# A change to a kernel

A Trainium2 kernel in Tile. Each change is traced through the code before it is run; then its result is given, and at the end why.

## The inputs

From the reference program:

~~~python
kernel_name = 'mk_adj_preln_d2_adj_256_1b63d0'
def setup_inputs(seed: int = 0):
    np.random.seed(seed)
    _w = jnp.asarray
    def _rec_inputs():
        import jax
        import jax.numpy as jnp
        _gk = jax.random.key(seed)
        x = -0.000929 + 1 * jax.random.normal(jax.random.fold_in(_gk, 1), (16, 1024, 256), jnp.float32)
        _w = (1.0 + jnp.arange(1024, dtype=jnp.float32)) ** -0.5
        _w = _w / _w.mean()
        _pij = jnp.clip(0.03125 * _w[:, None] * _w[None, :], 0.0, 1.0)
        _a = jax.random.uniform(jax.random.fold_in(_gk, 2), (16, 1024, 1024)) < _pij
        adj = _a.astype(jnp.int32)
        return x, adj
    x, adj = _rec_inputs()
    def _L0_gnn_setup():
        import jax, jax.numpy as jnp
        import numpy as np
        B, N, E, H = (2, 2048, 256, 4)
        DK = E // H
        key = jax.random.key(seed)
        ks = jax.random.split(key, 7)
        xav = lambda k, shape, fan_in, fan_out: jax.random.uniform(k, shape, minval=-1.0, maxval=1.0, dtype=jnp.float32) * np.sqrt(6.0 / (fan_in + fan_out))
        return {'node_embeddings': jax.random.normal(ks[0], (B, N, E), dtype=jnp.float32), 'adjacency_matrices': jax.random.randint(ks[1], (B, N, N), 0, 2, dtype=jnp.int32), 'Wq': xav(ks[2], (H, E, DK), E, DK), 'Wk': xav(ks[3], (H, E, DK), E, DK), 'Wv': xav(ks[4], (H, E, DK), E, DK), 'Wo': xav(ks[5], (E, E), E, E), 'bo': jnp.zeros((E,), dtype=jnp.float32)}
    _L0_gnn_all = _L0_gnn_setup()
    _L0_gnn_in = {k: v for k, v in _L0_gnn_all.items() if k in ('Wq', 'Wk', 'Wv', 'Wo', 'bo', )}
    del _L0_gnn_all
    def _L1_gnn_setup():
        import math
        import jax, jax.numpy as jnp
        import numpy as np
        B, N, E, H = (1, 4096, 256, 8)
        D = E // H
        key = jax.random.key(seed)
        ks = jax.random.split(key, 10)
        s = 1.0 / math.sqrt(E)
        return {'x': jax.random.normal(ks[0], (B, N, E), dtype=jnp.float32), 'adjacency': jax.random.randint(ks[1], (B, N, N), 0, 2, dtype=jnp.int32), 'Wq': jax.random.normal(ks[2], (E, E), dtype=jnp.float32) * s, 'bq': jnp.zeros((E,), dtype=jnp.float32), 'Wk': jax.random.normal(ks[3], (E, E), dtype=jnp.float32) * s, 'bk': jnp.zeros((E,), dtype=jnp.float32), 'Wv': jax.random.normal(ks[4], (E, E), dtype=jnp.float32) * s, 'bv': jnp.zeros((E,), dtype=jnp.float32), 'Wo': jax.random.normal(ks[5], (E, E), dtype=jnp.float32) * s, 'bo': jnp.zeros((E,), dtype=jnp.float32)}
    _L1_gnn_all = _L1_gnn_setup()
    _L1_gnn_in = {k: v for k, v in _L1_gnn_all.items() if k in ('Wq', 'bq', 'Wk', 'bk', 'Wv', 'bv', 'Wo', 'bo', )}
    del _L1_gnn_all
    return {
        "x": x,
        "adj": adj,
        "L0_gnn_Wq": _L0_gnn_in["Wq"],
        "L0_gnn_Wk": _L0_gnn_in["Wk"],
        "L0_gnn_Wv": _L0_gnn_in["Wv"],
        "L0_gnn_Wo": _L0_gnn_in["Wo"],
        "L0_gnn_bo": _L0_gnn_in["bo"],
        "L1_gnn_Wq": _L1_gnn_in["Wq"],
        "L1_gnn_bq": _L1_gnn_in["bq"],
        "L1_gnn_Wk": _L1_gnn_in["Wk"],
        "L1_gnn_bk": _L1_gnn_in["bk"],
        "L1_gnn_Wv": _L1_gnn_in["Wv"],
        "L1_gnn_bv": _L1_gnn_in["bv"],
        "L1_gnn_Wo": _L1_gnn_in["Wo"],
        "L1_gnn_bo": _L1_gnn_in["bo"],
    }
~~~

## The kernel

This version passes the check below. Parts that the changes do not touch are left out, as marked.

~~~python
import math
from contextlib import ExitStack
import concourse.bass as bass
import concourse.tile as tile
from concourse import mybir
from concourse.bass import ts
from concourse.masks import make_identity
from concourse._compat import with_exitstack
F32 = mybir.dt.float32
BF16 = mybir.dt.bfloat16
I32 = mybir.dt.int32
F8 = mybir.dt.float8e4
AF = mybir.ActivationFunctionType
ALU = mybir.AluOpType
PSUM = bass.MemoryType.PSUM
P = 128
EPS = 1e-5
HEADS = (4, 8)
LEAD = 2
SUM_MIN, SUM_MAX = 1e-15, 1e15
BIG = 1e20
MASKED = 1e30
MIN_INIT = 1e28
class Weights:
    pass
def load_weights(nc, const, a):
    w = Weights()
    def mat(src, name):
        t = const.tile([P, 2, 256], F32, tag=name, name=name)
        nc.scalar.dma_start(t, src.rearrange("(c p) f -> p c f", p=P))
        return t
    def row(src, name):
        t = const.tile([P, 256], F32, tag=name, name=name)
        nc.scalar.dma_start(t, src.partition_broadcast(P))
        return t
    def col(src, name):
        t = const.tile([P, 2], F32, tag=name, name=name)
        nc.scalar.dma_start(t, src.rearrange("(c p) -> p c", p=P))
        return t
    w.k, w.q, w.v, w.o = [], [], [], []
    for layer in range(2):
        for kind, mats in (("k", w.k), ("q", w.q), ("v", w.v), ("o", w.o)):
            mats.append(mat(a[f"w{kind}{layer}"], f"w{kind}{layer}"))
    w.bo = [row(a["bo0"], "bo0"), row(a["bo1"], "bo1")]
    w.bq = col(a["bq1"], "bq1")
    w.bk = col(a["bk1"], "bk1")
    w.bv = col(a["bv1"], "bv1")
    w.ident = const.tile([P, P], F32, tag="ident", name="ident")
    make_identity(nc, w.ident)
    w.identb = const.tile([P, P], BF16, tag="identb", name="identb")
    make_identity(nc, w.identb)
    w.ones = const.tile([P, 64], F32, tag="ones", name="ones")
    nc.gpsimd.memset(w.ones, 1.0)
    w.mhalf = const.tile([P, 4], F32, tag="mhalf", name="mhalf")
    nc.gpsimd.memset(w.mhalf, -0.5)
    return w
def fast_program(ctx, tc, a, w, chk):
    nc = tc.nc
    x, adj, out = a["x"], a["adj"], a["out"]
# ... lines 60 to 66 stand in the diff
    pp = ctx.enter_context(tc.tile_pool(name="pp", bufs=2))
    small = ctx.enter_context(tc.tile_pool(name="small", bufs=4))
    ps_s = ctx.enter_context(tc.tile_pool(name="ps_s", bufs=3, space=PSUM))
    ps_o = ctx.enter_context(tc.tile_pool(name="ps_o", bufs=1, space=PSUM))
    dram = ctx.enter_context(
        tc.tile_pool(name="dram", bufs=4, space=bass.MemoryType.DRAM)
    )
    nc.vector.memset(chk, 1.0)
    def psum_pair(name):
        return ps_s.tile([P, 2, 512], F32, tag="ps_s", name=name)
    bo = [w.bo[0]]
    def load_x(b):
        t = xp.tile([P, NT, E], F32, tag="x", name=f"x_{b}")
        for g in range(2):
            nc.sync.dma_start(
                t[:, ts(g, NT // 2), :],
                x[b, ts(g, N // 2), :].rearrange("(t p) e -> p t e", p=P),
            )
        return t
# ... lines 86 to 94 stand in the diff
                self.loaded += 1
        def turn(self):
            t = self.turned
            src = self.src.pop(t)
            pt = psum_pair(f"pm_{self.b}_{t}").bitcast(BF16)[:, 0, :].rearrange(
                "p (k q) -> p k q", q=P
            )
            for k in range(NT):
                nc.tensor.transpose(pt[:, k, :], src[:, ts(k, P)], w.identb)
            nc.scalar.activation(
# ... lines 105 to 123 stand in the diff
                self.mv[half] = small.tile([P, 4, 2], F32, tag="mv", name=f"mv_{n}")
            mv = self.mv[half]
            for i in tiles:
# ... lines 127 to 153 stand in the diff
            self.hT[half] = actp.tile([P, 2, 512], F32, tag="hT", name=f"hT_{self.n}_{half}")
            pt = psum_pair(f"ph_{self.n}_{half}")
            for c in range(2):
                for i in range(4):
# ... lines 158 to 163 stand in the diff
                for c in range(2):
                    nc.tensor.matmul(
                        pq[:, m, :], wt[self.layer][:, c, ts(m, P)], self.hT[half][:, c, :],
                        start=(c == 0), stop=(c == 1),
                    )
            to = dst[:, :, ts(half, 512)]
            if self.layer == 0:
                if is_q:
                    nc.vector.tensor_copy(to, pq)
                else:
                    nc.scalar.copy(to, pq)
            else:
                for m in range(2):
                    if is_q:
                        nc.vector.tensor_scalar_add(to[:, m, :], pq[:, m, :], w.bq[:, m : m + 1])
                    else:
                        nc.scalar.activation(
                            to[:, m, :], pq[:, m, :], AF.Identity, bias=w.bk[:, m : m + 1]
                        )
        def k(self, half):
            self.kq(half, False)
        def q(self, half):
            self.kq(half, True)
        def values(self, half):
            pv = psum_pair(f"pv_{self.n}_{half}").rearrange("p a (t e) -> p (a t) e", e=E)
            for i in range(4):
                for c in range(2):
                    nc.tensor.matmul(
                        pv[:, i, :], self.hT[half][:, c, ts(i, P)], w.v[self.layer][:, c, :],
                        start=(c == 0), stop=(c == 1),
                    )
            nc.scalar.copy(self.v[:, ts(half, 4), :], pv)
# ... lines 196 to 209 stand in the diff
                st = Step()
                st.gr, st.j, st.n, st.last = self, j, f"{self.n}_{j}", j == n_j - 1
                yield st
        def count(self, p, start, stop):
            if start:
                self.s = ps_o.tile([P, 512], F32, tag="pz", name=f"pz_{self.n}")
            for r in range(self.per):
                nc.tensor.matmul(
                    self.s[r * self.D : (r + 1) * self.D, :], w.ones[:, : self.D], p[:, r, :],
                    start=start, stop=stop,
                )
        def copy_out(self):
            self.ob = work.tile([P, 512], F32, tag="o", name=f"o_{self.n}")
            nc.scalar.copy(self.ob, self.o)
        def lanes(self, t):
            return t.rearrange("r (c f) -> (r c) f", f=self.n_f)
        def spread(self):
            s = work.tile([P, 512], F32, tag="s", bufs=1, name=f"s_{self.n}")
            nc.scalar.copy(s, self.s)
            sd = dram.tile([self.per, 512], F32, tag=f"sd{self.layer}", name=f"sd_{self.n}")
            nc.sync.dma_start(sd, s.rearrange("(r d) q -> r d q", d=self.D)[:, 0, :])
            self.sn = small.tile([P, self.n_f], F32, tag="sn", name=f"sn_{self.n}")
            nc.sync.dma_start(self.sn, self.lanes(sd))
        def invert(self):
            vn = small.tile([P, self.n_f], F32, tag="vn", name=f"vn_{self.n}")
            nc.vector.reciprocal(vn, self.sn)
            vd = dram.tile([self.per, 512], F32, tag=f"vd{self.layer}", name=f"vd_{self.n}")
            nc.sync.dma_start(self.lanes(vd), vn)
            self.inv = work.tile([P, 512], F32, tag="inv", bufs=1, name=f"inv_{self.n}")
            for r in range(self.per):
                nc.sync.dma_start(
                    self.inv[r * self.D : (r + 1) * self.D, :], vd[r].partition_broadcast(self.D)
                )
        def test(self):
            c = chk[:, : self.n_f]
            for bound, op in ((SUM_MIN, ALU.is_ge), (SUM_MAX, ALU.is_le)):
                ok = small.tile([P, self.n_f], F32, tag="ok", name=f"ok_{self.n}_{op.name}")
# ... lines 247 to 267 stand in the diff
        D = gr.D
        st.ps = [psum_pair(f"ps_{st.n}_{i}") for i in range(2)]
        st.blocks = []
        for i in range(4):
            r, kt = (i, st.j) if gr.layer else (i % 2, 2 * st.j + i // 2)
            st.blocks.append((r, kt))
            nc.tensor.matmul(
                st.ps[i // 2][:, i % 2, :],
                gr.inp.kT[r * D : (r + 1) * D, gr.g, ts(kt, P)],
                gr.inp.qT[r * D : (r + 1) * D, gr.g, ts(gr.qh, 512)],
                start=True, stop=True,
            )
    def exponentials(st, between):
        gr = st.gr
        odd = st.j % 2
        st.p = pp.tile([P, 4, 512], F32, tag=f"p{odd}", bufs=2 if odd else 3, name=f"p_{st.n}")
        for i in range(2):
            half = st.p[:, ts(i, 2), :]
# ... lines 286 to 292 stand in the diff
            if i == 0:
                between()
    def weigh(st):
        gr = st.gr
        D = gr.D
        if st.j == 0:
            gr.o = ps_o.tile([P, 512], F32, tag="po", name=f"po_{gr.n}")
        for i, (r, kt) in enumerate(st.blocks):
            h = gr.g * gr.per + r
            nc.tensor.matmul(
                gr.o[r * D : (r + 1) * D, :], gr.inp.v[:, kt, h * D : (h + 1) * D],
                st.p[:, i, :], start=(kt == 0), stop=(kt == NT - 1),
            )
    def add_tiles(st):
        gr = st.gr
        t = work.tile([P, 2, 512], F32, tag="t", bufs=3, name=f"t_{st.n}")
        engine = nc.vector if st.j else nc.gpsimd
        engine.tensor_add(t, st.p[:, 0:2, :], st.p[:, 2:4, :])
# ... lines 311 to 360 stand in the diff
                    copy()
# ... lines 362 to 434 stand in the diff
        inp.add_bias(half)
    for half in range(QH):
        inp.turn(half)
        inp.k(half)
# ... lines 439 to 446 stand in the diff
            pb, w.bv[:, c : c + 1].to_broadcast([P, P]), w.o[1][:, c, :],
            start=(c == 0), stop=(c == 1),
        )
# ... lines 450 to 505 stand in the diff
    ps = ctx.enter_context(tc.tile_pool(name="vps", bufs=1, space=PSUM))
    row = work.tile([P, 1], F32, tag="row", name="row")
    nc.vector.tensor_reduce(row, chk, mybir.AxisListType.X, ALU.min)
    tot = ps.tile([1, 1], F32, tag="tot", name="tot")
    nc.tensor.matmul(tot, row, w.ones[:, 0:1], start=True, stop=True)
    bad = work.tile([1, 1], I32, tag="bad", name="bad")
    nc.vector.tensor_scalar(bad, tot, -1.0, float(P), op0=ALU.mult, op1=ALU.add)
    return bad
def careful_program(ctx, tc, a, w):
    nc = tc.nc
    x, adj, out = a["x"], a["adj"], a["out"]
    B, N, E = x.shape
    NT = N // P
    actp = ctx.enter_context(tc.tile_pool(name="cact", bufs=1))
    bv = actp.tile([P, E], F32, tag="bv", name="c_bv")
    nc.sync.dma_start(bv, a["bv1"].partition_broadcast(P))
    work = ctx.enter_context(tc.tile_pool(name="cwork", bufs=2))
    small = ctx.enter_context(tc.tile_pool(name="csmall", bufs=4))
    ps_s = ctx.enter_context(tc.tile_pool(name="cps_s", bufs=2, space=PSUM))
    ps_t = ctx.enter_context(tc.tile_pool(name="cps_t", bufs=2, space=PSUM))
    ps_o = ctx.enter_context(tc.tile_pool(name="cps_o", bufs=1, space=PSUM))
    def layer_of(b, layer, xt):
        H = HEADS[layer]
        D = E // H
        per = P // D
        scale = 1.0 / math.sqrt(D)
        hT = actp.tile([P, 2, N], F32, tag="hT", name=f"c_hT_{layer}")
        qT = actp.tile([P, 2, N], F32, tag="qT", name=f"c_qT_{layer}")
        kT = actp.tile([P, 2, N], F32, tag="kT", name=f"c_kT_{layer}")
        v = actp.tile([P, NT, E], F32, tag="v", name=f"c_v_{layer}")
        for t in range(NT):
            n = f"c_{layer}_{t}"
            stats = small.tile([P, nc.vector.BN_STATS_DIM], F32, tag="stats", name=f"st_{n}")
            nc.vector.bn_stats(stats, xt[:, t, :])
            mv = small.tile([P, 2], F32, tag="mv", name=f"mv_{n}")
            nc.vector.bn_aggr(mv, stats)
            ve = small.tile([P, 1], F32, tag="ve", name=f"ve_{n}")
            nc.vector.tensor_scalar_add(ve, mv[:, 1:2], EPS)
            rstd = small.tile([P, 1], F32, tag="rstd", name=f"rstd_{n}")
            nc.gpsimd.tensor_tensor(rstd, ve, w.mhalf[:, 0:1], ALU.pow)
            hn = work.tile([P, E], F32, tag="hn", name=f"hn_{n}")
            nc.vector.tensor_scalar(
                hn, xt[:, t, :], mv[:, 0:1], rstd, op0=ALU.subtract, op1=ALU.mult
            )
            pt = ps_t.tile([P, 2, P], F32, tag="t", name=f"pht_{n}")
            for c in range(2):
                nc.tensor.transpose(pt[:, c, :], hn[:, ts(c, P)], w.ident)
            nc.vector.tensor_scalar_max(hT[:, :, ts(t, P)], pt, 0.0)
        for t in range(NT):
            pv = ps_t.tile([P, E], F32, tag="t", name=f"c_pv_{layer}_{t}")
            for c in range(2):
                nc.tensor.matmul(
                    pv, hT[:, c, ts(t, P)], w.v[layer][:, c, :], start=(c == 0), stop=(c == 1)
                )
            if layer == 0:
                nc.scalar.copy(v[:, t, :], pv)
            else:
                nc.vector.tensor_add(v[:, t, :], pv, bv)
        for half in range(N // 512):
            for m in range(2):
                for wt, dst in ((w.k[layer], kT), (w.q[layer], qT)):
                    is_q = dst is qT
                    pq = ps_t.tile(
                        [P, 512], F32, tag="t", name=f"c_pq_{layer}_{half}_{m}_{int(is_q)}"
                    )
                    for c in range(2):
                        nc.tensor.matmul(
                            pq, wt[:, c, ts(m, P)], hT[:, c, ts(half, 512)],
                            start=(c == 0), stop=(c == 1),
                        )
                    to = dst[:, m, ts(half, 512)]
                    if layer == 0:
                        nc.vector.tensor_scalar_mul(to, pq, -1.0 if is_q else 1.0)
                    elif is_q:
                        nc.vector.tensor_scalar(
                            to, pq, w.bq[:, m : m + 1], -1.0, op0=ALU.add, op1=ALU.mult
                        )
                    else:
                        nc.vector.tensor_scalar_add(to, pq, w.bk[:, m : m + 1])
        for t in range(NT):
            n = f"c_{layer}_{t}"
            ad = work.tile([P, N], I32, tag="ad", name=f"ad_{n}")
            nc.sync.dma_start(ad, adj[b, ts(t, P), :])
            mask = work.tile([P, N], F32, tag="mask", name=f"mask_{n}")
            nc.gpsimd.tensor_scalar(
                mask, ad, 0.0, MASKED,
# ... lines 592 to 596 left out
            for h in range(H):
                c, r0 = h // per, (h % per) * D
                s = ps_s.tile([P, N], F32, tag="s", name=f"ps_{n}_{h}")
                for half in range(N // 512):
                    nc.tensor.matmul(
                        s[:, ts(half, 512)], qT[r0 : r0 + D, c, ts(t, P)],
                        kT[r0 : r0 + D, c, ts(half, 512)], start=True, stop=True,
                    )
                sm = work.tile([P, N], F32, tag="sm", name=f"sm_{n}_{h}")
                nc.vector.tensor_tensor_reduce(
                    out=sm, in0=s, in1=mask, scale=scale, scalar=MIN_INIT,
                    op0=ALU.add, op1=ALU.min, accum_out=low[:, h : h + 1],
                )
                p = work.tile([P, N], F32, tag="p", name=f"p_{n}_{h}")
# ... lines 611 to 614 left out
                for q in range(2):
                    pt = ps_t.tile([P, 4, P], F32, tag="t", name=f"ppt_{n}_{h}_{q}")
                    for k in range(4):
                        nc.tensor.transpose(pt[:, k, :], p[:, ts(4 * q + k, P)], w.ident)
                    sb = work.tile([P, 4, P], F32, tag="pT", name=f"pT_{n}_{h}_{q}")
                    nc.vector.tensor_copy(sb, pt)
                    for k in range(4):
                        kt = 4 * q + k
                        nc.tensor.matmul(
                            o[:, h, :], sb[:, k, :], v[:, kt, h * D : (h + 1) * D],
                            start=(kt == 0), stop=(kt == NT - 1),
                        )
            inv = small.tile([P, H], F32, tag="inv", name=f"inv_{n}")
            nc.vector.reciprocal(inv, tot)
            cat = work.tile([P, E], F32, tag="cat", name=f"cat_{n}")
            nc.vector.tensor_tensor(
                cat.rearrange("p (h d) -> p h d", h=H), o,
                inv.unsqueeze(2).to_broadcast([P, H, D]), ALU.mult,
            )
            pt = ps_t.tile([P, 2, P], F32, tag="t", name=f"pct_{n}")
            for c in range(2):
                nc.tensor.transpose(pt[:, c, :], cat[:, ts(c, P)], w.ident)
            catT = work.tile([P, 2, P], F32, tag="catT", name=f"catT_{n}")
            nc.vector.tensor_copy(catT, pt)
            py = ps_t.tile([P, E], F32, tag="t", name=f"py_{n}")
            for c in range(2):
                nc.tensor.matmul(
                    py, catT[:, c, :], w.o[layer][:, c, :], start=(c == 0), stop=(c == 1)
                )
            y = work.tile([P, E], F32, tag="y", name=f"y_{n}")
            nc.vector.tensor_add(y, py, w.bo[layer])
            nc.vector.tensor_add(xt[:, t, :], xt[:, t, :], y)
    with tc.For_i(0, B, 1) as b:
        xt = actp.tile([P, NT, E], F32, tag="x", name="c_x")
        nc.sync.dma_start(xt, x[b, :, :].rearrange("(t p) e -> p t e", p=P))
        for layer in range(2):
            layer_of(b, layer, xt)
        nc.sync.dma_start(out[b, :, :].rearrange("(t p) e -> p t e", p=P), xt)
@with_exitstack
def kernel_body(
    ctx: ExitStack,
# ... lines 656 to 672 left out
):
# ... lines 674 to 678 left out
    B = x.shape[0]
    const = ctx.enter_context(tc.tile_pool(name="const", bufs=1))
# ... lines 681 to 684 left out
    bad = verdict(ctx, tc, w, chk)
# ... lines 686 to 690 left out
def kernel(**inputs):
# ... lines 692 to 696 left out
    def given(name):
        return _np.asarray(inputs[name])
# ... lines 699 to 718 left out
    arrays, args = {}, []
    for name, a in laid.items():
        a = _np.ascontiguousarray(a)
        arrays[f"in_{name}_dram"] = a
        args.append(
# ... lines 724 to 728 left out
    args.append(
# ... lines 730 to 733 left out
    with _tile.TileContext(nc) as tc:
        kernel_body(tc, *args)
    r = _run(nc, [arrays], core_ids=[0])
    return r.results[0]["out_0_dram"]
~~~

## The check

Each version is built for the chip and then run in the instruction-level simulator with its race detector on. The run must end, and the outputs must be finite and agree with the reference within bounds. A version can fail by a data race, a semaphore race, a deadlock, NaN or inf, wrong values, a read of memory that it has not written, or a refusal by the build. The simulator fills memory that was never written with NaN and refuses most reads of bytes that still belong to an earlier tile. Tile gives a tile its slot at its first write; tiles of one tag take their slots in the order in which the code first writes them, while other ready work may be reordered; a deadlock over slots is found when the kernel is built.

## Change 1, to the kernel above

~~~diff
--- before.py
+++ after.py
@@ -60,7 +60,7 @@
     B, N, E = x.shape
     NT = N // P
     QH = N // 512
-    xp = ctx.enter_context(tc.tile_pool(name="xp", bufs=2))
+    xp = ctx.enter_context(tc.tile_pool(name="xp", bufs=3))
     adjp = ctx.enter_context(tc.tile_pool(name="adjp", bufs=3))
     actp = ctx.enter_context(tc.tile_pool(name="actp", bufs=2))
     work = ctx.enter_context(tc.tile_pool(name="work", bufs=2))
@@ -86,9 +86,10 @@
     class Mask:
         def __init__(self, b):
             self.b, self.src, self.loaded, self.turned = b, {}, 0, 0
-            self.m = actp.tile([P, NT, N], F8, tag="mask", name=f"mask_{b}")
         def load(self):
             t = self.loaded
+            if t == 0:
+                self.m = actp.tile([P, NT, N], F8, tag="mask", bufs=3, name=f"mask_{self.b}")
             if t < NT:
                 self.src[t] = adjp.tile([P, N], BF16, tag="adj", name=f"adj_{self.b}_{t}")
                 nc.gpsimd.dma_start(self.src[t], adj[self.b, ts(t, P), :])
@@ -105,19 +106,15 @@
                 self.m[:, :, ts(t, P)], pt, AF.Identity, bias=w.mhalf[:, 0:1], saturate=False
             )
             self.turned += 1
+            self.load()
         def second(self):
             nc.vector.tensor_scalar(
                 self.m, self.m, -0.5, 0.5, op0=ALU.not_equal, op1=ALU.subtract, saturate=False
             )
     class Inputs:
-        def __init__(self, b, layer, xt):
-            n = f"{b}_{layer}"
-            self.b, self.layer, self.x, self.n = b, layer, xt, n
-            self.hn, self.hT = {}, {}
-            self.qT = actp.tile([P, 2, N], F32, tag="qT", name=f"qT_{n}")
-            self.kT = actp.tile([P, 2, N], F32, tag="kT", name=f"kT_{n}")
-            self.v = actp.tile([P, NT, E], F32, tag="v", name=f"v_{n}")
-            self.mv, self.rstd = {}, {}
+        def __init__(self, b, layer):
+            self.b, self.layer, self.n = b, layer, f"{b}_{layer}"
+            self.hn, self.hT, self.mv, self.rstd = {}, {}, {}, {}
         def stats(self, half, tiles=range(4)):
             n = f"{self.n}_{half}"
             if 0 in tiles:
@@ -127,27 +124,27 @@
                 stats = small.tile(
                     [P, nc.vector.BN_STATS_DIM], F32, tag="stats", name=f"st_{n}_{i}"
                 )
-                nc.vector.bn_stats(stats, self.x[:, 4 * half + i, :])
+                nc.vector.bn_stats(stats, xs[self.b][:, 4 * half + i, :])
                 nc.vector.bn_aggr(mv[:, i, :], stats)
             if 3 in tiles:
                 ve = small.tile([P, 4], F32, tag="ve", name=f"ve_{n}")
-                nc.vector.tensor_scalar_add(ve, mv[:, :, 1], EPS)
+                nc.gpsimd.tensor_scalar_add(ve, mv[:, :, 1], EPS)
                 self.rstd[half] = small.tile([P, 4], F32, tag="rstd", name=f"rstd_{n}")
                 nc.gpsimd.tensor_tensor(self.rstd[half], ve, w.mhalf, ALU.pow)
-        def norm(self, half, tiles=range(4), engine=nc.vector):
+        def norm(self, half, tiles=range(4)):
             n = f"{self.n}_{half}"
             if 0 in tiles:
                 self.hn[half] = work.tile([P, 4, E], F32, tag="hn", name=f"hn_{n}")
             for i in tiles:
-                engine.tensor_scalar(
-                    self.hn[half][:, i, :], self.x[:, 4 * half + i, :],
+                nc.gpsimd.tensor_scalar(
+                    self.hn[half][:, i, :], xs[self.b][:, 4 * half + i, :],
                     self.mv[half][:, i, 0:1], self.rstd[half][:, i : i + 1],
                     op0=ALU.subtract, op1=ALU.mult,
                 )
         def add_bias(self, half):
-            xs = self.x[:, ts(half, 4), :]
+            rows = xs[self.b][:, ts(half, 4), :]
             nc.gpsimd.tensor_add(
-                xs, xs, bo[self.layer].unsqueeze(1).to_broadcast([P, 4, E])
+                rows, rows, bo[self.layer].unsqueeze(1).to_broadcast([P, 4, E])
             )
         def turn(self, half):
             hn = self.hn.pop(half)
@@ -158,6 +155,10 @@
                     nc.tensor.transpose(pt[:, c, ts(i, P)], hn[:, i, ts(c, P)], w.ident)
             nc.scalar.activation(self.hT[half], pt, AF.Relu)
         def kq(self, half, is_q):
+            if half == 0 and not is_q:
+                self.qT = actp.tile([P, 2, N], F32, tag="qT", name=f"qT_{self.n}")
+                self.kT = actp.tile([P, 2, N], F32, tag="kT", name=f"kT_{self.n}")
+                self.v = actp.tile([P, NT, E], F32, tag="v", name=f"v_{self.n}")
             wt, dst = (w.q, self.qT) if is_q else (w.k, self.kT)
             pq = psum_pair(f"pq_{self.n}_{half}_{int(is_q)}")
             for m in range(2):
@@ -196,14 +197,15 @@
     class Step:
         pass
     class Group:
-        def __init__(self, inp, mask, qh, g, cat):
-            self.inp, self.m, self.qh, self.g, self.cat = inp, mask.m, qh, g, cat
+        def __init__(self, inp, mask, qh, g, half):
+            self.inp, self.mask, self.qh, self.g, self.half = inp, mask, qh, g, half
             self.layer = inp.layer
             self.D = E // HEADS[self.layer]
             self.per = P // self.D
             self.scale = 1.0 / math.sqrt(self.D)
             self.n = f"{inp.n}_{qh}_{g}"
             self.n_f = self.per * 512 // P
+            self.hurry = False
         def steps(self):
             n_j = NT if self.layer else NT // 2
             for j in range(n_j):
@@ -247,21 +249,23 @@
                 nc.gpsimd.tensor_scalar(ok, self.sn, bound, 1.0, op0=op, op1=ALU.mult)
                 nc.gpsimd.tensor_mul(c, c, ok)
         def normalize(self):
-            nc.gpsimd.tensor_mul(self.cat[:, self.g, :], self.ob, self.inv)
+            if self.g == 0:
+                self.half.cat = work.tile([P, 2, 512], F32, tag="cat", name=f"cat_{self.n}")
+            nc.gpsimd.tensor_mul(self.half.cat[:, self.g, :], self.ob, self.inv)
         def end_half(self):
             inp, qh = self.inp, self.qh
             py = psum_pair(f"py_{self.n}").rearrange("p a (t e) -> p (a t) e", e=E)
             for i in range(4):
                 for c in range(2):
                     nc.tensor.matmul(
-                        py[:, i, :], self.cat[:, c, ts(i, P)], w.o[self.layer][:, c, :],
+                        py[:, i, :], self.half.cat[:, c, ts(i, P)], w.o[self.layer][:, c, :],
                         start=(c == 0), stop=(c == 1),
                     )
-            xs = inp.x[:, ts(qh, 4), :]
-            nc.vector.tensor_add(xs, py, xs)
+            rows = xs[inp.b][:, ts(qh, 4), :]
+            nc.vector.tensor_add(rows, py, rows)
             if self.layer:
                 nc.sync.dma_start(
-                    out[inp.b, ts(qh, 512), :].rearrange("(t p) e -> p t e", p=P), xs
+                    out[inp.b, ts(qh, 512), :].rearrange("(t p) e -> p t e", p=P), rows
                 )
     def scores(st):
         gr = st.gr
@@ -286,7 +290,7 @@
             kt = st.blocks[2 * i][1]
             nc.vector.scalar_tensor_tensor(
                 out=half,
-                in0=gr.m[:, kt, ts(gr.qh, 512)].unsqueeze(1).to_broadcast([P, 2, 512]),
+                in0=gr.mask.m[:, kt, ts(gr.qh, 512)].unsqueeze(1).to_broadcast([P, 2, 512]),
                 scalar=BIG, in1=st.ps[i], op0=ALU.mult, op1=ALU.min,
             )
             nc.scalar.activation(half, half, AF.Exp, scale=gr.scale)
@@ -311,50 +315,34 @@
         if st.j:
             nc.gpsimd.tensor_add(t, t, gr.t)
         gr.t = t
-    def count_steps(st, steps, i):
-        gr = st.gr
-        if st.j in (3, 5, 7):
-            gr.count(steps[i - 3].p, st.j == 3, False)
-        if st.j >= 6:
-            gr.count(st.p, False, st.last)
-        elif st.j % 2:
-            one = steps[i - 1].p
-            nc.gpsimd.tensor_add(one, one, st.p)
     def layer_steps(inp, mask):
         steps = []
         for qh in range(QH):
-            cat = work.tile([P, 2, 512], F32, tag="cat", name=f"cat_{inp.n}_{qh}")
+            half = Step()
             for g in range(2):
-                steps += Group(inp, mask, qh, g, cat).steps()
+                steps += Group(inp, mask, qh, g, half).steps()
         return steps
     class Stream:
-        def __init__(self, steps, fill):
+        def __init__(self, steps):
             self.steps, self.due = steps, {}
-            for i, f in fill:
-                self.later(i, f)
-        def later(self, i, f):
-            self.due.setdefault(i, []).append(f)
-        def ahead(self, i):
-            scores(self.steps[i])
-            exponentials(self.steps[i], lambda: None)
-        def run(self, begin):
+        def later(self, i, f, *args):
+            self.due.setdefault(i, []).append((f, args))
+        def run(self):
             steps = self.steps
             n = len(steps)
-            for i in range(begin, n + LEAD):
+            for i in range(n + LEAD):
                 now = steps[i] if i < n else None
                 st = steps[i - LEAD] if i >= LEAD else None
                 if now:
                     scores(now)
                 copy = lambda: None
                 if st:
-                    gr = st.gr
                     weigh(st)
-                    if gr.layer:
-                        count_steps(st, steps, i - LEAD)
+                    if st.gr.layer:
+                        self.count_steps(i, st)
                     if st.last:
-                        copy = gr.copy_out
-                        if i < n + LEAD - 1:
-                            self.end_group(i, gr)
+                        copy = st.gr.copy_out
+                        self.end_group(i, st.gr)
                 if now:
                     exponentials(now, copy)
                 else:
@@ -362,73 +350,48 @@
                 one = steps[i - 1] if 1 <= i <= n else None
                 if one and one.gr.layer == 0:
                     add_tiles(one)
-                for f in self.due.pop(i, []):
-                    f()
+                for f, args in self.due.pop(i, []):
+                    f(*args)
+            while self.due:
+                for f, args in self.due.pop(min(self.due)):
+                    f(*args)
+        def count_steps(self, i, st):
+            gr = st.gr
+            if st.j % 2 == 0 and not (gr.hurry and st.j == NT - 2):
+                return
+            if gr.hurry and st.j >= NT - 2:
+                if st.last:
+                    self.counted(i, gr)
+                gr.count(st.p, False, st.last)
+            else:
+                one = self.steps[i - LEAD - 1].p
+                nc.gpsimd.tensor_add(one, one, st.p)
+                self.later(i + 2, gr.count, one, st.j == 1, st.last)
+        def counted(self, i, gr):
+            for entry in [e for e in self.due.get(i, []) if e[0] == gr.count]:
+                self.due[i].remove(entry)
+                gr.count(*entry[1])
         def end_group(self, i, gr):
             if gr.layer == 0:
                 gr.count(gr.t, True, True)
+            elif not gr.hurry:
+                i += 2
             self.later(i, gr.spread)
             self.later(i + 2, gr.invert)
             self.later(i + 3, gr.test)
             self.later(i + (5 if gr.layer else 4), gr.normalize)
             if gr.g == 1:
                 self.later(i + (7 if gr.layer else 5), gr.end_half)
-    def border(mine, old, nxt, mask, last, ahead):
-        def other(f, *args):
-            if nxt is not None:
-                getattr(nxt, f)(*args)
-        def turn(n=1):
-            for _ in range(n):
-                if mask is not None:
-                    mask.turn()
-                    mask.load()
-        turn(2)
-        other("turn", 0)
-        turn()
-        mine.stats(0)
-        mine.norm(0)
-        other("k", 0)
-        last.count(last.t, True, True)
-        last.spread()
-        other("add_bias", 0)
-        turn()
-        other("q", 0)
-        mine.turn(0)
-        mine.add_bias(0)
-        other("values", 0)
-        last.invert()
-        last.test()
-        turn()
-        other("stats", 1)
-        mine.k(0)
-        other("norm", 1)
-        turn()
-        mine.q(0)
-        old.second()
-        last.normalize()
-        last.end_half()
-        other("turn", 1)
-        other("add_bias", 1)
-        turn()
-        mine.values(0)
-        mine.stats(1)
-        other("k", 1)
-        mine.norm(1)
-        turn()
-        other("q", 1)
-        mine.turn(1)
-        mine.add_bias(1)
-        other("values", 1)
-        mine.k(1)
-        ahead(0)
-        mine.q(1)
-        ahead(1)
-        mine.values(1)
-    xs = {0: load_x(0)}
-    mask = Mask(0)
+    xs = {}
+    def open_x(b):
+        xs[b] = load_x(b)
+    for b in range(2):
+        open_x(b)
+    masks = [Mask(b) for b in range(B)]
+    inputs = [[Inputs(b, layer) for b in range(B)] for layer in range(2)]
     for t in range(3):
-        mask.load()
-    inp = Inputs(0, 0, xs[0])
+        masks[0].load()
+    inp = inputs[0][0]
     for half in range(QH):
         inp.stats(half)
         inp.norm(half)
@@ -439,8 +402,7 @@
         inp.q(half)
         inp.values(half)
     for t in range(NT):
-        mask.turn()
-        mask.load()
+        masks[0].turn()
     pb = psum_pair("pb")[:, 0, :E]
     for c in range(2):
         nc.tensor.matmul(
@@ -450,56 +412,69 @@
     bo1 = small.tile([P, E], F32, tag="bo1", bufs=1, name="bo1v")
     nc.vector.tensor_add(bo1, pb, w.bo[1])
     bo.append(bo1)
-    def next_inputs(b, at):
-        if b >= B:
-            return None, []
-        nxt = Inputs.__new__(Inputs)
-        def load():
-            xs[b] = load_x(b)
-            nxt.__init__(b, 0, xs[b])
-        def pieces(*tiles):
-            return lambda: nxt.norm(0, tiles, nc.gpsimd)
-        def new_mask():
-            masks[b] = Mask(b)
-            masks[b].load()
-        return nxt, [
-            (at, load),
-            (at + 2, lambda: nxt.stats(0, range(2))),
-            (at + 3, lambda: nxt.stats(0, range(2, 4))),
-            (at + 4, pieces(0)),
-            (at + 5, pieces(1, 2)),
-            (at + 6, pieces(3)),
-            (at - 4, new_mask),
-            (at - 3, lambda: masks[b].load()),
-            (at - 2, lambda: masks[b].load()),
-        ]
-    masks = {}
-    steps = layer_steps(inp, mask)
-    nxt, fill = next_inputs(1, 9)
-    stream = Stream(steps, fill)
-    stream.run(0)
+    steps = layer_steps(inputs[0][0], masks[0])
+    first, second = {0: 0}, {}
     for b in range(B):
-        more = b + 1 < B
-        mine = Inputs(b, 1, xs[b])
-        steps = layer_steps(mine, mask)
-        fill = []
-        nn = new = None
-        if more:
-            n1 = len(steps)
-            nn, starts = next_inputs(b + 2, n1 + 9)
-            fill += starts
-            new = masks.pop(b + 1)
-        last = stream.steps[-1].gr
-        after = Stream(steps, fill)
-        border(mine, mask, nxt, new, last, after.ahead)
-        if more:
-            mask = new
-            steps += layer_steps(nxt, mask)
-        stream, nxt = after, nn
-        stream.run(LEAD)
-    last = stream.steps[-1].gr
-    for f in (last.spread, last.invert, last.test, last.normalize, last.end_half):
-        f()
+        if b + 1 < B:
+            first[b + 1] = len(steps)
+            steps += layer_steps(inputs[0][b + 1], masks[b + 1])
+        second[b] = len(steps)
+        steps += layer_steps(inputs[1][b], masks[b])
+    steps[-1].gr.hurry = True
+    stream = Stream(steps)
+    later = stream.later
+    def norms(inp, half, i):
+        later(i, inp.stats, half, (0, 1))
+        later(i + 1, inp.stats, half, (2, 3))
+        later(i + 2, inp.norm, half, (0, 1))
+        later(i + 3, inp.norm, half, (2, 3))
+        later(i + 4, inp.add_bias, half)
+    def half_inputs(inp, half, at, mask=None):
+        later(at[0], inp.turn, half)
+        for i, f in zip(at[1:], (inp.k, inp.q, inp.values)):
+            if mask is not None:
+                later(i, mask.turn)
+            later(i, f, half)
+    for t in range(3):
+        later(t, masks[1].load)
+    for half in range(QH):
+        norms(inputs[0][1], half, 4 * half)
+    half_inputs(inputs[0][1], 0, (4, 5, 6, 7), masks[1])
+    half_inputs(inputs[0][1], 1, (9, 10, 11, 12), masks[1])
+    later(8, masks[1].turn)
+    later(13, masks[1].turn)
+    for b in range(B):
+        mine = inputs[1][b]
+        if b in second and b + 1 < B:
+            a = first[b + 1]
+            norms(mine, 0, a)
+            half_inputs(mine, 0, (a + 4, a + 5, a + 6, a + 7))
+            later(a + 13, masks[b].second)
+            d = 3 if b == 0 else 0
+            norms(mine, 1, a + 4 + d)
+            mask = masks[b + 2] if b + 2 < B else None
+            if mask is not None:
+                for t in range(3):
+                    later(a + 4 + t, mask.load)
+                later(a + 10 + d, mask.turn)
+                later(a + 11 + d, mask.turn)
+            half_inputs(mine, 1, (a + 9 + d, a + 10 + d, a + 11 + d, a + 12 + d))
+            c = second[b]
+            if b + 2 < B:
+                other = inputs[0][b + 2]
+                later(a + 9, open_x, b + 2)
+                norms(other, 0, a + 11)
+                norms(other, 1, a + 14)
+                half_inputs(other, 0, (c + 2, c + 6, c + 10, c + 12), mask)
+                half_inputs(other, 1, (c + 4, c + 16, c + 18, c + 22), mask)
+            else:
+                last = inputs[1][b + 1]
+                norms(last, 0, c)
+                half_inputs(last, 0, (c + 4, c + 6, c + 8, c + 10))
+                norms(last, 1, c + 7)
+                half_inputs(last, 1, (c + 12, c + 14, c + 16, c + 18))
+                later(c + 20, masks[b + 1].second)
+    stream.run()
 def verdict(ctx, tc, w, chk):
     nc = tc.nc
     work = ctx.enter_context(tc.tile_pool(name="vwork", bufs=1))
~~~

### Trace

**Step 1. Hunks in order.**
- `xp` goes from 2 to 3 slots (x is 8 KiB a partition).
- `Mask.m` is created in the first `load`, tag `mask`, `bufs=3`. `turn` now ends with `self.load()`.
- `Inputs` loses `x` and reads `xs[self.b]`. `qT`, `kT` and `v` are created in the first `k`. `ve` and `norm` move to GpSimd.
- `Group` holds `mask`, `half` and `hurry`. `cat` is created in `normalize` when `g == 0`.
- `count_steps` adds pairs and defers the `count` of each pair by two iterations. `counted` is new.
- `border` and `next_inputs` go. One `Stream` of all steps takes over, with hand-placed `later` calls.

**Step 2. SBUF bytes per partition, in 32-byte units.**
- const: 8×2048 + 2×1024 + 3×32 + 512 + 256 + 256 + 32 = 19584. `chk` is declared in lines left out; its widest use is 16 floats, 64 bytes, giving 19648.
- xp 3×8192 = 24576; adjp 3×2048 = 6144.
- actp: mask 24576, qT, kT and v 16384 each, hT 8192: 81920.
- work: hn 8192, o 4096, s 2048, inv 2048, t 12288, cat 8192: 36864.
- pp: 24576 + 16384 = 40960.
- small: stats, mv, ve and rstd 128 each, sn, vn and ok 256 each, bo1 1024: 2304 (taking `BN_STATS_DIM` as at most 8).

The sum is 212416. The Trainium skill (SBUF) gives about 208 KiB after the descriptor scratch, that is about 212,800, so about 400 bytes remain. It fits by this sum, though an unseen reservation could upset it. PSUM stays at 3×2 + 2 = 8 banks.

**Step 3. Step numbers.** Layer 0 has 4 groups of 4 steps, layer 1 has 4 groups of 8. L0[0] is 0..15. For b=0, `first[1]`=16 and `second[0]`=32; for b=1 they are 64 and 80; for b=14 they are 688 and 704. L1[15] is 736..767. A step s is weighed at i = s+2.

**Step 4. Are the inputs of batch 1 ready by step 16?** Mask 1 loads at 0, 1, 2 and turns at 5, 6, 7, 8, 10, 11, 12, 13: eight turns. Turn t pops `src[t]`; three loads plus one after each turn keep it present, and `if t < NT` stops the ninth. Half 0 norms at 2 and 3 and turns at 4; half 1 norms at 6 and 7 and turns at 9. The last `values` is at 12. `k` precedes `q` and `values`, so `self.qT` and `self.v` exist by then. All names are bound.

**Step 5. Does layer 1 of batch 0 read finished x rows?** L0[0] half 0 ends at step 7, weighed at 9, `end_half` at 14; its statistics run at 16. Half 1 ends at step 15, weighed at 17, `end_half` at 22; `d = 3` puts its statistics at 16+4+3 = 23. `bo[1]` is appended before the run. `values(1)` is at 31, before step 32. `masks[0].second` at 29 lies between the last L0[0] exponential (15) and 32.

**Step 6. A middle trip and the last.** At b=1, a=64, c=80: L0[1] finished long ago, so `d = 0` is sound. Mask 3 loads at 68..70 and turns at 74, 75, 86, 90, 92, 96, 98, 102, eight in all, before step 112. At b=14, `norms(last, 0, 704)` follows `end_half` at 702, and `norms(last, 1, 711)` follows 710. `values(1)` is at 722 and `second` at 724, before 736.

**Step 7. Slots of qT, kT, v, hT, hn, mask.** Order is (0,0), (0,1) at 5, (1,0) at 21, (0,2) at 38, (1,1) at 69. The tile replaced was last read at 17, 33 and 65 respectively. (1,15) at 710 replaces (0,15), last read at 705. hT: other halves turn at c+2 and c+4, last read at c+22; the preceding pair ended by a+15. hn: other halves are written from a+13 and a+16, after the own turns at or before a+12. Mask b+2 is first written at a+10 or later, when mask b-1 was last read at a-1. These hold in code order.

**Step 8. Is x's third slot free in time?** `later(a + 9, open_x, b + 2)` at b=1 writes x_3 at 73. x_0 is last used by L1[0]'s final `end_half`: last step 63, weighed at 65, `i += 2`, then +7, so 74. The new load precedes the old tile's last reader in code. The load needs x_0's release, which needs the `tensor_add` into `rows` and the output DMA. Neither needs x_3, so other ready work may pass the waiting load. `norms(other, 0, a + 11)` comes later still and takes no PSUM pair. No cycle.

**Step 9. The single `inv` slot.** L1's last group ends at e = a+1: invert at e+4, normalize at e+7. The next L0 group ends at e+4 and inverts at e+6, one iteration before the old `inv` is read. Does that normalize need anything from the new one? It reads `ob` and the old `inv` and writes a `cat` already allocated at `g == 0`. It depends on nothing of L0, so it can be placed while the new DMA waits. The slot is late but not locked. For `o`, L0's second copy at e+8 takes the slot freed at e+7.

**Step 10. Counts.** For odd j, `self.steps[i - LEAD - 1].p` is step j-1 of the same group. It was weighed one iteration earlier, so the in-place add follows that read. An even p written at s is counted at s+5, and the fourth p0 tile comes at s+6: three slots suffice. Odd p is last read at its own weigh iteration, before the second-next exponential. Starts: `st.j == 1` begins and j=7 stops. j=7's count is queued before `spread` for the same i+2. The next group's start comes at e+4, or e+4 in `end_group` for layer 0, so one `pz` slot serves. Each block r starts its own 32-partition quadrant, and layer 0's blocks cover two each. By the Trainium skill (PSUM), `first_mm` clears only the bank within the quadrants written, so the groups are separate.

**Step 11. The hurried group.** j=1 and j=3 count at the iterations of j=3 and j=5. j=6 counts its p at once. At j=7 `counted` runs the j=5 pair due then and removes it, and p of j=7 closes the sum. All eight tiles are counted once, and the start comes first. The `while self.due` loop drains invert through `end_half`.

**Step 12. Operands.** `nc.gpsimd.tensor_scalar_add(ve, ...)` and the GpSimd `norm` touch SBUF only; `py`, `pq` and `st.ps` stay with Vector and Scalar. `cat` is written for both g before `end_half`: layer 1 normalizes at e+7, `end_half` at e+9; layer 0 at e+4 and e+5.

**Step 13. Weighing.** No read precedes its writer, and the sums stay complete. The riskiest new access is `open_x` at a+9 into a slot still owned until a+10; it closes because `nc.vector.tensor_add(rows, py, rows)` and the output DMA need nothing of the new tile. The `inv` slot is alike. Remaining doubt: the margin of about 400 bytes (H) and a slot deadlock (D). The forecast is a pass.

Verdict before the run: it passes the check (chance of passing: 80 in 100).

### Result

The version deadlocked.

~~~text
DeadlockException: Deadlock detected!
Tile x_3_2694 (needed by I-2695, InstDMACopy from kernel.py::81) is waiting for a slot of tag 'x' of pool 'xp' (bufs=3); all of that tag's slots are held by x_0_128, x_1_131, x_2_1258.
Tile ps_2_0_1_1_1_0_2849 (needed by I-2851, InstMatmult from kernel.py::278) is waiting for a slot of tag 'ps_s' of pool 'ps_s' (bufs=3); all of that tag's slots are held by ps_2_0_1_1_0_0_2805, ps_2_0_1_1_0_1_2806, pv_1_1_1_2823.
If the tiles on a line above must be live at the same time, raise bufs= for their tag or give some of them another tag.
  line 709, in kernel: with _tile.TileContext(nc) as tc:
~~~

## Trying a fix

The first line of the message has `x_3` waiting while `x_0`, `x_1` and `x_2` hold all three slots of `x`. In trip b=1, a=64, so `later(a + 9, open_x, b + 2)` queues that load at 73. The last step of L1[0] is 63: weighed at 65, its `end_half` comes at 65+2+7=74. There the output DMA, last user of `x_0`, is issued on the same `nc.sync` queue behind the waiting load. Batch 3's statistics at 75 then hold Vector, so the pairs of step 76 stay unread, and step 77's `ps_2_0_1_1_1_0` waits in the second line. The load at `a + 9` beside the new `i += 2` sets this off. The load must follow `end_half`. At a+10 it would still precede it, since `open_x` was registered earlier; a+11 supplies the order and costs no SBUF, unlike a fourth slot.

~~~diff
--- before.py
+++ after.py
@@ -463,5 +463,5 @@
             if b + 2 < B:
                 other = inputs[0][b + 2]
-                later(a + 9, open_x, b + 2)
+                later(a + 11, open_x, b + 2)
                 norms(other, 0, a + 11)
                 norms(other, 1, a + 14)
~~~

The output DMA of the old x at a+10 now precedes the load at a+11 in every trip. `open_x` is registered before `norms(other, 0, a + 11)`, so `xs[b + 2]` is bound and written before its first statistics. No space total changes. The `inv` slot is also requested early, but its last reader is on GpSimd, not behind the waiting Sync DMA, and the message names no such wait. The thin SBUF margin and a fault hidden behind this one remain. Chance of passing: 84 in 100.

The patched version passed the check.

The run confirms that ordering the load after `end_half` removes the deadlock, though the patched version was not run on a chip. It does not isolate the Vector backlog, which was inferred. The forecast's "in every trip" is too wide: at b=0 the third slot is still free. The patch cures the fault for the check and gives up the two iterations between load and statistics. No second place needed mending: the early `inv` request stays and passes.

## Why change 1 failed

The rule that decides the case comes from the code's order and the run: under `tc.manual_schedule()`, as here, a slot's next load must not precede, on its own queue, the store that frees the slot.

The replaced code kept it by one iteration. With n1 steps in the stream, its layer-1 `end_half` fell at n1+8, and `next_inputs(b + 2, n1 + 9)` put the load at n1+9.

On a chip. The build stops while the instructions are being ordered, so no program exists and nothing reaches a chip.

The trace in hindsight. Step 8 reached the place and had both iterations, then closed it with "other ready work may pass the waiting load" and "No cycle". It assumed that the output DMA could overtake the load without asking which queue each uses. `load_x` and `end_half` both print `nc.sync.dma_start`, the load earlier in code.

The same step dismissed `norms` because it "takes no PSUM pair". The `bn_stats` that `norms` queues runs on Vector, which must also empty the score pairs. Step 13 named the access as the riskiest and repeated the closing.

Setting the removed `(at, load)` with `n1 + 9` beside the new `i += 2` would have shown a one-iteration margin turned into a one-iteration deficit.

Step 9's `inv` overlap, invert at 71 before normalize at 72, is counted rightly. Its last reader is on GpSimd, and the patched version passes with it unchanged. Step 2's total of 212416 recounts correctly, and no space refusal came.

To carry over. When a change delays a tile's last use, or replaces the schedule that ordered it, recompute the iteration of the load that reuses its slot. If that load comes before the freeing store on the same queue, and `tc.manual_schedule()` keeps that queue in the written order, do not close the suspicion by supposing that the store overtakes it.
